# A change to a kernel

A Trainium2 kernel in raw Bass. Each change is traced through the code before it is run; then its result is given, and at the end why.

## The inputs

From the reference program:

~~~python
kernel_name = 'mk_early_fusion_d1_tok_img768_r4_0cab35'
~~~

The reference program's inputs, by name, type and shape:

~~~text
x: float32 [4, 3, 96, 96]
txt: float32 [4, 512, 192]
L0_tok_W: float32 [192, 768]
L0_tok_b: float32 [192]
L0_tok_class_token: float32 [1, 192]
L0_tok_pos_embedding: float32 [37, 192]
L0_attn_w_qkv: float32 [192, 576]
L0_attn_b_qkv: float32 [576]
L0_attn_w_out: float32 [192, 192]
L0_attn_b_out: float32 [192]
L0_attn_w_mem: float32 [192, 192]
L0_attn_b_mem: float32 [192]
L0_attn_memory: float32 [1, 64, 192]
L0_ffn_router_w: float32 [8, 192]
L0_ffn_w1: float32 [8, 192, 768]
L0_ffn_w2: float32 [8, 768, 192]
~~~

## The kernel

This version passes the check below. Parts that the changes do not touch are left out, as marked.

~~~python
from contextlib import ExitStack
import concourse.bass as bass
from concourse import mybir
from concourse.alu_op_type import AluOpType as ALU
F32 = mybir.dt.float32
BF16 = mybir.dt.bfloat16
U32 = mybir.dt.uint32
I32 = mybir.dt.int32
F32R = mybir.dt.float32r
ACT = mybir.ActivationFunctionType
AX = mybir.AxisListType.X
P = 128
B = 4
D = 192
DL = D - P
H, HD = 12, 16
NPATCH = 36
NIMG = NPATCH + 1
NTXT = 512
T = NIMG + NTXT
TT = 5
NT = B * TT
# ... lines 23 to 25 left out
GH = 4
G = H // GH
# ... lines 28 to 32 left out
QC = 183
NC = T // QC
VW = 32
NE, DFF, TOPK = 8, 768, 2
FC = DFF // P
SLOT_TILES = (B * T * TOPK + NE * (P - 1)) // P
EXP_TILES = (B * T + P - 1) // P
# ... lines 40 to 46 stand in the diff
R = 3
PB = 4
C_ID, C_TRI, C_ONE = 0, P, 2 * P
C_PREF = 3 * P
C_TAU = C_PREF + NE
C_K = C_TAU + SLOT_TILES
# ... lines 53 to 69 stand in the diff
        "rstd": 2.0, "ln2": 0.3, "ln2T": 0.3, "router": 0.4, "whi": 2.0, "wload": 0.5}
LAG = 0.21
MODE = 0.11
# ... lines 73 to 84 left out
def needs(s):
    kind, i = s[0], s[1]
    batch = G * NC * TT
# ... lines 88 to 114 left out
    if kind == "value":
        return [("exp", i)] + ([("keep", i // TT - 1)] if i % TT == 0 and i else [])
    if kind == "keep":
        b = i // (G * NC)
# ... lines 119 to 126 stand in the diff
    if kind == "ln2":
        return [("rstd", i // TT)]
    return [(before[kind], i)] if kind in before else []
class Clocks:
# ... lines 131 to 133 left out
        self.at = {("refined", 0): 0.0}
    def on(self, engine, cost, ready=0.0):
        self.now[engine] = max(self.now[engine], ready) + cost
        return self.now[engine]
    def ready(self, s):
        when = 0.0
        for k in needs(s):
            if k not in self.at:
                return None
            if not (s[0] == "score" and k[0] == "value"):
                when = max(when, self.at[k])
        return when
    def idle(self, s):
        when, i = self.ready(s), s[1]
# ... lines 148 to 155 left out
    def issue(self, s):
        kind, i, at, on = s[0], s[1], self.at, self.on
        when, end, done = self.ready(s), None, None
# ... lines 159 to 174 left out
        elif kind in ("ln1", "ln2"):
# ... lines 176 to 178 left out
        elif kind in ("xT", "attT", "ln2T"):
# ... lines 180 to 182 left out
        elif kind in ("qk", "v"):
# ... lines 184 to 213 left out
        elif kind == "rstd":
            at[s] = on("DVE", 0.9, on("ACT", 3.2, on("DVE", 0.25)))
# ... lines 216 to 224 stand in the diff
def plan():
    front = lambda b: [("ln1", b * TT), ("ln1", b * TT + 1), ("xT", b * TT)] + [s for t in range(TT + 1) for s in (
# ... lines 227 to 231 left out
    merge = lambda b: [s for t in range(TT + 2) for s in (
# ... lines 233 to 235 left out
    gate = lambda b: [("rstd", b)] + [s for t in range(TT + 2) for s in (
# ... lines 237 to 239 left out
    units, NG = TT * NC, B * G
    scores, values, images, maxes, rest, loads, weights = streams = [[] for _ in range(7)]
    def spread(stream, stages, start, end):
        cost = [WORK.get(s[0], 0.1) for s in stages]
        done = 0.0
        for s, c in zip(stages, cost):
            stream.append((start + (end - start) * (done + c / 2) / sum(cost), s))
            done += c
# ... lines 248 to 255 left out
    spread(images, [s for b in range(1, B) for s in [("img", b)] + [("moments", b * TT + t) for t in range(TT)]] +
           [("first", 1)], -20.0, -12.0)
# ... lines 258 to 262 left out
    for b in range(B):
        at = b * G * units
        if b + 1 < B:
            spread(rest, front(b + 1), at, at + units * (1 + PHASE) - LEAD)
# ... lines 267 to 278 stand in the diff
        due = min(x for x, _, _ in first)
        choice = [(clocks.idle(s) + PULL * (x - due), x, n, s) for x, n, s in first
                  if x <= due + AHEAD and clocks.idle(s) is not None]
        _, _, n, s = min(choice)
# ... lines 283 to 291 stand in the diff
        "maxT": "A", "norm": "D", "attT": "A", "proj": "D", "ln2T": "A", "router": "D", "rank": "DD"}
def ring_plan():
    place, drains, count = {}, [], {"A": 0, "D": 0}
    for s in [("mem",), ("img", 0), ("memT",)] + ORDER + [("rank",)]:
        for part, who in enumerate(JOBS.get(s[0], "")):
# ... lines 297 to 301 left out
def build(nc, a, out):
    ctx = ExitStack()
    sb = lambda name, shape, dt=F32: ctx.enter_context(nc.sbuf_tensor(name, shape, dt))
    sem = lambda name: ctx.enter_context(nc.semaphore(name))
    with ctx:
        cst = sb("cst", [P, C_N])
        ident, tri, ones = cst[:, C_ID:C_ID + P], cst[:, C_TRI:C_TRI + P], cst[:, C_ONE:C_ONE + P]
        identb = sb("identb", [P, P], BF16)
# ... lines 310 to 316 stand in the diff
        xl = ctx.enter_context(top("xl", [P, 2, 2 * P], F32R))
        yb = ctx.enter_context(top("yb", [P, 2, D]))
        hg = ctx.enter_context(top("hg", [P, 2, DFF]))
        hTh = ctx.enter_context(top("hTh", [P, 2, DFF], F32R))
        hTl = ctx.enter_context(top("hTl", [P, 2, DFF], F32R))
# ... lines 322 to 346 left out
        oh = sb("oh", [P, 2, NT, NE])
        w8 = sb("w8", [P, NT, NE])
        w8b = sb("w8b", [P, NT, NE])
        posn = sb("posn", [P, NT, NE])
        both = sb("both", [P, NT, NE])
        m12 = sb("m12", [P, 2, NT])
# ... lines 353 to 371 stand in the diff
        row1 = sb("row1", [P, SLOT_TILES])
# ... lines 373 to 379 stand in the diff
            for sl in range(2):
                qst.append(asb(f"qst{sl}", [P, H, T], BF16))
                kst.append(asb(f"kst{sl}", [P, H, KEYS], BF16))
                val.append(asb(f"val{sl}", [P, 6, H, VW]))
                if sl == 0:
                    qk = asb("qk", [P, 2, 2 * D])
# ... lines 386 to 403 stand in the diff
        ring = [rings[:, i, :] for i in range(R)]
        swap = nc.dram_tensor("parts_transposed", (B, 2 * D, 3, KEYS), BF16, kind="Internal").ap()
# ... lines 406 to 412 stand in the diff
        s_dr = {"A": sem("s_drain_act"), "D": sem("s_drain_dve")}
        s_chain = sem("s_chain")
        s_achain = sem("s_achain")
        s_const = sem("s_const")
        s_var, s_r0 = sem("s_var"), sem("s_r0")
        s_xn = sem("s_xn")
# ... lines 419 to 422 left out
        s_swap = sem("s_swap_stored")
        s_load = [sem(f"s_stacked_group{j}") for j in range(G)]
        s_neg = sem("s_neg")
        s_mrow = sem("s_mrow")
        s_moff = sem("s_moff")
        s_score, s_exp, s_value, s_keep = sem("s_score"), sem("s_exp"), sem("s_value"), sem("s_keep")
        s_att = sem("s_att")
        s_ln2 = sem("s_ln2")
        s_shift, s_p = sem("s_shift"), sem("s_p")
# ... lines 432 to 438 stand in the diff
        s_mx, s_mxT = sem("s_slot_xT_ps"), sem("s_slot_xT")
        s_h, s_g, s_hTp = sem("s_hidden"), sem("s_gelu"), sem("s_hiddenT_ps")
        s_hThi, s_hT = sem("s_hiddenT_high"), sem("s_hiddenT")
        s_y, s_ysum, s_ysb = sem("s_y"), sem("s_y_sum"), sem("s_y_sbuf")
        s_acc = sem("s_accumulated")
        W = DFF // 2
        N_CONST = 14
        def bank(key):
            return ring[PLACE[key] % R]
        def job_free(eng, key):
            k = PLACE[key] - R
            if k >= 0:
                who, n = DRAINS[k]
                eng.wait_ge(s_dr[who], n)
        def job_done(eng, key):
            eng.wait_ge(s_ring, PLACE[key] + 1)
# ... lines 455 to 460 stand in the diff
        @block.sync
        def _(sp):
            sp.dma_start(cst[:], a["cst"]).then_inc(ld_cst, 16)
            def load(dst, src, done):
                sp.dma_start(dst[0][:], a[src][0:P, :]).then_inc(done, 16)
                sp.dma_start(dst[1][:], a[src][P:P + dst[1].shape[0], :]).then_inc(done, 16)
# ... lines 467 to 485 left out
            for s in ORDER:
# ... lines 487 to 509 left out
                elif s[0] == "ln2":
# ... lines 511 to 514 left out
                    sp.wait_ge(s_ln2, i + 1)
                    sp.dma_start(out[r:r + n, :], h_all[0:n, i, :]).then_inc(s_hst, 16)
                    sp.dma_start(xrow[r:r + n, 0:D], xn[0:n, i, :]).then_inc(s_xst, 16)
# ... lines 518 to 533 stand in the diff
                (v[:], 0.0), (v[:, 0:TT - 1, :, HD:HD + 1], 1.0),
                (v[0:NIMG, TT - 1:TT, :, HD:HD + 1], 1.0), (v[MEM:P, TT:TT + 1, :, HD:HD + 1], 1.0))] + [
                     (xT[1][DL:DL + 1, :, :], 1.0), (qk[0:MEM, 0, 0:D], 0.0), (mv[:], 1.0), (mx[:], 0.0),
                     (mt[:], 0.0), (logit[:], 0.0)]
            for k, (dst, v) in enumerate(fills):
                pool.memset(dst, v).then_inc(s_const, 1)
                pool.wait_ge(s_const, k + 1)
            steps = [0]
            def link(ins):
# ... lines 543 to 548 stand in the diff
                    _, i, step = s
                    n = rows_of(i % TT)
                    high, middle, low = (qkp[0:n, i % 2, part, :] for part in range(3))
# ... lines 552 to 556 left out
                    else:
                        link(pool.tensor_copy(middle, rest[0:n, :]))
                        link(pool.tensor_tensor(low, rest[0:n, :], middle, ALU.subtract))
# ... lines 560 to 597 stand in the diff
                pool.wait_ge(s_ysb, i + 1)
                if i == 0:
                    pool.wait_ge(s_hst, 16 * (NT + 1))
# ... lines 601 to 607 left out
        def _(act):
# ... lines 609 to 642 left out
            for s in ORDER:
# ... lines 644 to 681 left out
                elif kind == "score":
                    n = s[1]
                    act.wait_ge(s_score, n + 1)
                    if n >= PB:
                        act.wait_ge(s_value, n - PB + 1)
                    act.activation(pr[:, n % PB], psS[:, n % 2, :, 0:2 * QC], ACT.Exp, scale=HD ** -0.5).then_inc(s_exp, 1)
                elif kind == "keep":
                    c = s[1]
                    g, q = divmod(c, NC)
                    b = g // G
# ... lines 692 to 698 stand in the diff
                    act.activation(w8b[:], w8[:], ACT.Exp).then_inc(s_p, 1)
# ... lines 700 to 721 stand in the diff
                act.wait_ge(s_h, i + 1)
                act.wait_ge(s_hTp, i - 1) if not isinstance(i, int) or i >= 2 else None
                act.activation(hg[:, cur, :].rearrange("p (a f) -> p a f", a=2), psS[:, cur, :, 0:W], ACT.Gelu_apprx_tanh).then_inc(s_g, 1)
            def high(i, cur):
                act.wait_ge(s_hTp, i + 1)
                act.wait_ge(s_y, i - 1) if not isinstance(i, int) or i >= 2 else None
                for half in range(2):
                    act.activation(hTh[:, cur, half * W:(half + 1) * W], ring[1 + half][:, 0:W], ACT.Copy).then_inc(s_hThi, 1)
            def result(i, cur):
                act.wait_ge(s_ysum, i + 1)
                act.wait_ge(s_acc, 16 * i - 16) if not isinstance(i, int) or i >= 2 else None
# ... lines 733 to 738 stand in the diff
                    gelu(i + 1, 1 - cur)
# ... lines 740 to 749 left out
        def _(pe):
# ... lines 751 to 784 left out
            for s in ORDER:
# ... lines 786 to 854 left out
                elif kind == "value":
# ... lines 856 to 873 left out
                    ins.then_inc(s_value, 1)
                elif kind == "norm":
                    l = s[2]
                    if t == 0:
                        pe.wait_ge(s_keep, (b + 1) * G * NC)
# ... lines 879 to 885 stand in the diff
                    job_free(pe, s + (0,))
                    transpose2(bank(s + (0,)), att[0:n, i % 2, :], n).then_inc(s_ring, 1)
                elif kind == "proj":
                    drained(pe, ("attT", i, 0))
                    job_free(pe, s + (0,))
                    group(bank(s + (0,))[0:n, 0:D], [(xT[k][:, i % 2, 0:n], wout[k][:]) for k in range(2)]).then_inc(s_ring, 1)
                elif kind == "ln2T":
                    pe.wait_ge(s_ln2, i + 1)
                    job_free(pe, s + (0,))
                    transpose2(bank(s + (0,)), xn[0:n, i, :], n).then_inc(s_ring, 1)
                elif kind == "router":
                    drained(pe, ("ln2T", i, 0))
                    job_free(pe, s + (0,))
# ... lines 899 to 913 stand in the diff
                return pe.value_load(tex[0:1, bass.ds(i, 1)], min_val=0, max_val=NE - 1)
            def slot_T(i, cur, pair, down_next=False):
                pe.wait_ge(s_mxT, 1) if isinstance(i, int) and i == 1 else None
                pe.wait_ge(s_x[cur], 16 * (pair + 1))
                pe.transpose(ring[0][:, 0:P], mx_in[:, cur, 0:P], ident)
                if down_next:
                    pe.wait_ge(s_hT, 2 * i - 3)
# ... lines 921 to 932 stand in the diff
                for c in range(FC):
                    ins = pe.transpose(ring[1 + c // 3][:, (c % 3) * P:(c % 3 + 1) * P], hg[:, cur, c * P:(c + 1) * P], ident)
                ins.then_inc(s_hTp, 1)
            def down(i, cur, e):
# ... lines 937 to 950 stand in the diff
            up(0, 0, load_expert(0))
# ... lines 952 to 957 stand in the diff
                    e, e2 = load_expert(i), load_expert(i + 2)
                    slot_T(i + 2, u, pair + 1, True)
# ... lines 960 to 969 left out
        def _(dve):
            steps = [0]
            def link(ins):
                steps[0] += 1
                ins.then_inc(s_chain, 1)
                dve.wait_ge(s_chain, steps[0])
# ... lines 976 to 1080 left out
                    dve.tensor_tensor(prod[0:n, l], src[:, :, :, 0:HD], r, ALU.mult).then_inc(s_dr["D"], 1)
# ... lines 1082 to 1091 left out
                    dve.tensor_tensor(h_all[0:n, i, :], bank(s + (0,))[0:n, 0:D], h_all[0:n, i, :], ALU.add).then_inc(s_dr["D"], 1)
# ... lines 1093 to 1102 left out
                    dve.tensor_copy(logit[0:n, i, :], bank(s + (0,))[0:n, 0:NE]).then_inc(s_dr["D"], 1)
            drained(dve, ("router", NT - 1, 0))
            wide = lambda x: x.rearrange("p (i o) -> p i o", o=1).to_broadcast([P, NT, NE])
            pref = cst[:, C_PREF:C_PREF + NE].rearrange("p (o e) -> p o e", o=1).to_broadcast([P, NT, NE])
            work = logit
            for c in range(2):
# ... lines 1109 to 1114 left out
                if c == 0:
                    link(dve.tensor_scalar(w8b[:], oh[:, 0], -3.0e38, None, ALU.mult))
# ... lines 1117 to 1202 stand in the diff
                dve.tensor_copy(xh[:, cur, :], ring[0][:, 0:2 * P]).then_inc(s_xh, 1)
                dve.wait_ge(s_xh, i + 1)
                dve.tensor_tensor(xl[:, cur, :], ring[0][:, 0:2 * P], xh[:, cur, :], ALU.subtract).then_inc(s_mxT, 1)
            def low(i, cur):
                for half in range(2):
                    cols = slice(half * W, (half + 1) * W)
# ... lines 1209 to 1211 left out
            def total(i, cur):
# ... lines 1213 to 1232 left out
def kernel(x, txt, L0_tok_W, L0_tok_b, L0_tok_class_token, L0_tok_pos_embedding, L0_attn_w_qkv, L0_attn_b_qkv,
# ... lines 1234 to 1243 left out
    patchT = np.zeros((PC, P, B, NIMG), x.dtype)
    patchT[:, :, :, 1:] = pt.reshape(PC, P, B, NPATCH)
# ... lines 1246 to 1255 stand in the diff
    cst[0, C_SEL] = 1
    cst[1, C_SEL + 1:C_SEL + NIMG] = 1
# ... lines 1258 to 1266 stand in the diff
    mem = f(L0_attn_memory)[0]
    arrays = {
# ... lines 1269 to 1284 left out
    ins, aps = {}, {}
# ... lines 1286 to 1293 left out
~~~

## The check

Each version is built for the chip and then run in the instruction-level simulator with its race detector on. The run must end, and the outputs must be finite and agree with the reference within bounds. A version can fail by a data race, a semaphore race, a deadlock, NaN or inf, wrong values, a read of memory that it has not written, or a refusal by the build. The simulator fills memory that was never written with NaN and refuses most reads of bytes that still belong to an earlier tile.

## Change 1, to the kernel above

~~~diff
--- before.py
+++ after.py
@@ -40,7 +40,8 @@
 EPS = 1e-5
 NROWS = B * T + P
 HOTS = 10
-SW = 1536
+STEP = 1.5 * P * 2.0 ** 23
+SW = 1152
 Q_PARTS, K_PARTS = (0, 0, 0, 1, 1, 2), (0, 1, 2, 0, 1, 0)
 QKC = 2 * D // P
 CHUNKS_OF = ((0, 2), (2, 3))
@@ -53,17 +54,18 @@
 C_VALID = C_K + EXP_TILES
 C_SEL = C_VALID + NT
 C_ROW = C_SEL + NIMG
-C_EMPTY = C_ROW + NT
+C_EMPTY = C_ROW + 2 * NT
 C_COL = C_EMPTY + 1
 C_N = C_COL + P
 def rows_of(t):
     return P if t < TT - 1 else NIMG
-def weight_chunks():
-    cuts = lambda n: [(c, min(SW, n - c)) for c in range(0, n, SW)]
-    return [(w, c, n) for w, total in (("w1a", NE * DFF), ("w1b", NE * DFF), ("w2", NE * FC * D))
-            for c, n in cuts(total)]
-CHUNKS = weight_chunks()
-EARLY = 4
+WEIGHTS = ("w1a", "w1b", "w2")
+CHUNKS = [(e, w) for e in range(NE) for w in WEIGHTS]
+A_HIGH, A_LOW, B_BOTH, W2 = 0, DFF, 2 * DFF, 3 * DFF
+EW = W2 + FC * 2 * D
+EARLY = 11
+BEFORE = 15
+EARLY_DFF = 3 * 3
 LEAD = 16
 PHASE = 0.42
 WORK = {"xT": 0.3, "qk": 1.3, "v": 0.7, "split": 0.75, "stack": 0.5, "max": 0.8, "norm": 0.8, "attT": 0.3, "proj": 1.4,
@@ -119,8 +121,10 @@
         return [("value", i * TT + TT - 1)] + ([("att", (b - 1) * TT - 1)] if b >= 2 else [])
     if kind == "norm":
         return [("keep", (i // TT + 1) * G * NC - 1)] + ([("turned", i - 2)] if i >= 2 and s[2] else [])
-    if kind == "whi" and i == 0:
-        return [("value", (B - 1) * batch - 1), ("load", B - 1, G - 1)]
+    if kind == "wload":
+        return [("value", (B - 1) * batch - 1), ("load", B - 1, G - 1)] + ([("att", (B - 1) * TT - 1)] if i >= EARLY_DFF else [])
+    if kind == "whi":
+        return [("landed", i)]
     before = {"attT": "att", "proj": "attT", "ln2": "rstd", "ln2T": "ln2", "router": "ln2T"}
     if kind == "rstd":
         return [("proj", i * TT + TT - 1)]
@@ -216,9 +220,9 @@
         elif kind == "router":
             done = on("DVE", 0.2, end)
         elif kind == "whi":
-            on("ACT", 1.46)
+            on("ACT", (0.81, 1.62, 1.15)[i % 3], when)
         elif kind == "wload":
-            on("SP", 0.5)
+            at[("landed", i)] = on("SP", 0.5, when) + 5.0
         if done is not None and span(s) is not None and kind not in ("score", "value"):
             self.free[slot] = done
         at.setdefault(s, when)
@@ -267,12 +271,10 @@
             loads += [(at + units * (1 + PHASE) - LEAD + 3.0 * j, ("load", b + 1, j)) for j in range(G)]
         if b > 0:
             spread(rest, merge(b - 1) + gate(b - 1), at + (units * (1 + PHASE) - LEAD if b + 1 < B else 0), at + G * units)
-    w = list(range(EARLY))
-    early = [("wload", k) for k in w[:2]]
-    for k in w:
-        early += [("whi", k)] + ([("wload", k + 2)] if k + 2 in w else [])
-    early += [("wload", EARLY), ("wload", EARLY + 1)]
-    spread(weights, early, (NG - G) * units + 1, NG * units)
+    early = [("wload", k) for k in range(EARLY_DFF)] + [("whi", k) for k in range(EARLY_DFF)]
+    spread(weights, early, (NG - G) * units + 1, (NG - 1) * units)
+    spread(weights, [("wload", k) for k in range(EARLY_DFF, EARLY)] + [("whi", k) for k in range(EARLY_DFF, EARLY)],
+           (NG - 1) * units, NG * units - 4)
     order, clocks, head = [], Clocks(), [0] * len(streams)
     while any(h < len(x) for h, x in zip(head, streams)):
         first = [(x[h][0], n, x[h][1]) for n, (h, x) in enumerate(zip(head, streams)) if h < len(x)]
@@ -283,9 +285,8 @@
         clocks.issue(s)
         order.append(s)
         head[n] += 1
-    late = [[("whi", k)] + ([("wload", k + 2)] if k + 2 < len(CHUNKS) else []) for k in range(EARLY, len(CHUNKS))]
-    order += sum(late[0:2], []) + merge(B - 1) + sum(late[2:4], []) + gate(B - 1)
-    order += sum(late[4:5], []) + [("gates",)] + sum(late[5:], [])
+    order += merge(B - 1) + gate(B - 1) + [("gates",)] + [("wload", k) for k in range(EARLY, len(CHUNKS))]
+    order += [("whi", k) for k in range(EARLY, len(CHUNKS))]
     return order
 ORDER = plan()
 JOBS = {"img": "D", "mem": "AA", "memT": "AA", "xT": "A", "qk": "A", "v": "A", "stack": "A", "max": "D",
@@ -310,7 +311,8 @@
         top = lambda name, shape, dt=F32: nc.sbuf_tensor(name, shape, dt, side="right")
         with top("rows", [P, 2, NT, D]) as rows:
             h_all, xn = rows[:, 0], rows[:, 1]
-        with top("hot", [P, 2, HOTS, P], F32R) as hot, top("sel", [P, 2, HOTS, 3, SLOT_TILES], F32R) as sel:
+        with (top("first_slots", [P, 3 * 2 * 2 * P]), top("hot", [P, 2 * NT, P], BF16) as hot,
+              top("at", [P, 2 * NT, SLOT_TILES], BF16) as at, top("sel", [P, 2, HOTS, 3, SLOT_TILES], BF16) as sel):
             pass
         mx_in = ctx.enter_context(top("mx_in", [P, 2, 2 * P]))
         xh = ctx.enter_context(top("xh", [P, 2, 2 * P], F32R))
@@ -353,19 +355,23 @@
         dd = sb("dd", [P, NT])
         gsum = sb("gsum", [P, NT])
         gw = sb("gw", [P, 2, NT])
-        pre = sb("pre", [P, 2, NT + 1, NE])
+        upto = sb("upto", [P, NE, NT])
+        keep = sb("keep", [P, NE, NT])
+        one8 = sb("one8", [P, NE])
+        colb = sb("colb", [P, P], BF16)
+        taub = sb("taub", [P, SLOT_TILES], BF16)
+        rowb = sb("rowb", [P, NT, 2], BF16)
+        picked = sb("picked", [P, 2, NT, NE])
         cmp = sb("cmp", [P, NE, EXP_TILES])
         nt_e = sb("nt_e", [P, NE])
-        end = sb("end", [P, 2, NE])
+        end = sb("end", [P, NE])
         base = sb("base", [P, NE])
         slotf = sb("slotf", [P, 2, NT])
-        slot = sb("slot", [P, 2, NT], I32)
-        within_i = sb("within_i", [P, 2, NT], I32)
-        tile_i = sb("tile_i", [P, 2, NT], I32)
-        within = sb("within", [P, 2, NT])
-        tile = sb("tile", [P, 2, NT])
-        weights = sb("weights", [P, 2, NT, 3], F32R)
-        at = sb("at", [P, HOTS, SLOT_TILES])
+        near = sb("near", [P, 2, NT])
+        within = sb("within", [P, 2, NT], BF16)
+        tile = sb("tile", [P, 2, NT], BF16)
+        gparts = sb("gparts", [P, 2, NT, 3], BF16)
+        grest = sb("grest", [P, 2, 2, NT])
         tcmp = sb("tcmp", [P, SLOT_TILES, NE])
         texf = sb("texf", [P, SLOT_TILES])
         tex = sb("tex", [P, SLOT_TILES], I32)
@@ -373,7 +379,7 @@
         rowf = sb("rowf", [P, SLOT_TILES])
         row = sb("row", [P, SLOT_TILES], U32)
         gate_of = sb("gate_of", [P, SLOT_TILES])
-        stage = sb("stage", [P, 2, SW])
+        stage = sb("stage", [P, 2, SW], F32R)
         with ExitStack() as attention:
             asb = lambda name, shape, dt=F32: attention.enter_context(nc.sbuf_tensor(name, shape, dt))
             qst, kst, val = [], [], []
@@ -386,18 +392,17 @@
                     qkp = asb("qk_parts", [P, 2, 3, 2 * D], BF16)
                     rest = asb("rest", [P, 2 * D])
                     partsT = asb("partsT", [P, QKC, 3, KEYS], BF16)
+                    oT = [asb("oT0", [P, G, 2, T])]
             mx = asb("mx", [P, 2, TT, GH])
             mt = asb("mt", [P, 2, TT, GH, 2])
             mp = asb("mp", [P, 2, TT, GH, 4], BF16)
             mrow = asb("mrow", [MROW + 8, T], BF16)
             pr = asb("pr", [P, PB, 2, 2 * QC])
-            oT = asb("oT", [P, 2, G, 2, T])
+            oT.append(asb("oT1", [P, G, 2, T]))
             rec = asb("rec", [P, 2, G, GH])
             prod = asb("prod", [P, 2, G, GH, HD])
             att = asb("att", [P, 2, D])
-        w1a = [sb("w1a_high", [P, NE * DFF], F32R), sb("w1a_low", [P, NE * DFF], F32R)]
-        w1b = sb("w1b", [P, NE * DFF], F32R)
-        w2 = sb("w2", [P, NE * FC, 2, D], F32R)
+        wts = sb("wts", [P, NE, EW], F32R)
         psS = ctx.enter_context(nc.psum_tensor("psS", [P, 2, 2, 512], F32))
         psO = ctx.enter_context(nc.psum_tensor("psO", [P, 512], F32))
         rings = ctx.enter_context(nc.psum_tensor("rings", [P, R, 512], F32))
@@ -406,7 +411,8 @@
         xrow = nc.dram_tensor("normalised", (NROWS, 2 * P), F32, kind="Internal").ap()
         ld_cst, ld_img, ld_first, ld_txt, ld_qkv, ld_mem, ld_out = (sem(n) for n in (
             "ld_cst", "ld_img", "ld_first_txt", "ld_txt", "ld_qkv", "ld_mem", "ld_out"))
-        ld_w = [sem("ld_weights_even"), sem("ld_weights_odd")]
+        ld_w = [sem(f"ld_weights_up{e}") for e in range(NE)]
+        ld_w2 = [sem(f"ld_weights_down{e}") for e in range(NE)]
         s_whi, s_wlo = sem("s_weights_high"), sem("s_weights_low")
         s_hst, s_xst = sem("s_residual_stored"), sem("s_normalised_stored")
         s_ring = sem("s_ring")
@@ -432,7 +438,7 @@
         s_hot = sem("s_hot")
         s_onehot = sem("s_onehot")
         s_list = sem("s_list")
-        s_route = sem("s_route")
+        s_route, s_gates = sem("s_route"), sem("s_gates")
         s_half = sem("s_y_half")
         s_xh = sem("s_slot_xT_high")
         s_x = [sem("s_slot_x_even"), sem("s_slot_x_odd")]
@@ -455,6 +461,12 @@
         def drained(eng, key):
             who, n = DRAINS[PLACE[key]]
             eng.wait_ge(s_dr[who], n)
+        def expert_part(k):
+            e, w = CHUNKS[k]
+            blocks = wts[:, e, W2:EW].rearrange("p (x l d) -> p x l d", l=2, d=D)
+            return {"w1a": (wts[:, e, A_HIGH:A_HIGH + DFF], wts[:, e, A_LOW:A_LOW + DFF]),
+                    "w1b": (wts[0:DL, e, B_BOTH:W2], wts[DL:P, e, B_BOTH:W2]),
+                    "w2": (blocks[:, :, 0, :], blocks[:, :, 1, :])}[w]
         def split_done(eng, i, step):
             eng.wait_ge(*((s_split, 2 * i + step + 1) if i < TT else (s_split_pool, 2 * (i - TT) + step + 1)))
         block = ctx.enter_context(nc.Block())
@@ -518,16 +530,26 @@
                     sp.dma_start(xrow[r:r + n, D:2 * P], xn[0:n, i, P:D]).then_inc(s_xst, 16)
                 elif s[0] == "wload":
                     k = s[1]
-                    w, c, n = CHUNKS[k]
-                    if k >= 2:
-                        sp.wait_ge(s_wlo, k - 1)
+                    e, w = CHUNKS[k]
+                    if k == 0:
+                        sp.wait_ge(s_value, (B - 1) * G * NC * TT)
+                        split_done(sp, NT - 1, 1)
+                        sp.wait_ge(s_swap, 16 * B)
+                    elif k == EARLY_DFF:
+                        sp.wait_ge(s_att, (B - 1) * TT)
+                    elif k == EARLY:
+                        sp.wait_ge(s_value, B * G * NC * TT)
+                    elif k == 3 * (NE - 2) + 2:
+                        job_done(sp, ("attT", NT - 1, 0))
+                    raw = expert_part(k)
                     if w == "w1b":
-                        for half in range(2):
-                            sp.dma_start(stage[half * DL:(half + 1) * DL, k % 2, 0:n],
-                                         a["w1"][P:D, c:c + n]).then_inc(ld_w[k % 2], 16)
+                        for dst in raw:
+                            sp.dma_start(dst.bitcast(F32), a["w1"][P:D, e * DFF:(e + 1) * DFF]).then_inc(ld_w[e], 16)
+                    elif w == "w1a":
+                        sp.dma_start(raw[1].bitcast(F32), a["w1"][0:P, e * DFF:(e + 1) * DFF]).then_inc(ld_w[e], 16)
                     else:
-                        src = a["w1"][0:P, c:c + n] if w == "w1a" else a["w2"][:, c:c + n]
-                        sp.dma_start(stage[:, k % 2, 0:n], src).then_inc(ld_w[k % 2], 16)
+                        sp.dma_start(raw[1].bitcast(F32), a["w2"][:, e * FC * D:(e + 1) * FC * D].rearrange(
+                            "p (x d) -> p x d", d=D)).then_inc(ld_w2[e], 16)
         @block.gpsimd
         def _(pool):
             fills = [f for v in val for f in (
@@ -543,6 +565,18 @@
                 steps[0] += 1
                 ins.then_inc(s_pchain, 1)
                 pool.wait_ge(s_pchain, steps[0])
+            def low_part(k):
+                e, w = CHUNKS[k]
+                high, low = expert_part(k)
+                pool.wait_ge(s_whi, k + 1)
+                if w == "w1b":
+                    high = stage[DL:P, e % 2, 0:DFF]
+                for x in range(3):
+                    part = slice(x * DFF // 3, (x + 1) * DFF // 3) if w != "w2" else slice(x * FC // 3, (x + 1) * FC // 3)
+                    at_part = (slice(None), part) if w != "w2" else (slice(None), part, slice(None))
+                    ins = pool.tensor_tensor(low[at_part], low[at_part].bitcast(F32), high[at_part], ALU.subtract)
+                ins.then_inc(s_wlo, 1)
+                pool.wait_ge(s_wlo, k + 1)
             split_done(pool, TT - 1, 1)
             for s in ORDER:
                 if s[0] == "split" and s[1] >= TT:
@@ -560,38 +594,23 @@
                     pool.sem_inc(s_split_pool, 1)
                 elif s[0] == "whi":
                     k = s[1]
-                    w, c, n = CHUNKS[k]
-                    pool.wait_ge(s_whi, k + 1)
-                    if w == "w2":
-                        blocks = n // D
-                        cuts = [blocks * x // 3 for x in range(4)]
-                        for x0, x1 in zip(cuts, cuts[1:]):
-                            block = w2[:, c // D + x0:c // D + x1]
-                            ins = pool.tensor_tensor(block[:, :, 1, :],
-                                                     stage[:, k % 2, x0 * D:x1 * D].rearrange("p (x d) -> p x d", d=D),
-                                                     block[:, :, 0, :], ALU.subtract)
-                    else:
-                        for x in range(0, n, n // 3):
-                            cols = slice(c + x, c + x + n // 3)
-                            if w == "w1b":
-                                ins = pool.tensor_tensor(w1b[DL:P, cols], stage[DL:P, k % 2, x:x + n // 3], w1b[DL:P, cols],
-                                                         ALU.subtract)
-                            else:
-                                ins = pool.tensor_tensor(w1a[1][:, cols], stage[:, k % 2, x:x + n // 3], w1a[0][:, cols],
-                                                         ALU.subtract)
-                    ins.then_inc(s_wlo, 1)
-                    pool.wait_ge(s_wlo, k + 1)
+                    if k < BEFORE:
+                        low_part(k)
             def gather(i):
                 pool.indirect_dma_start(
                     out=mx_in[:, i % 2, :], out_offset=None, in_=xrow,
                     in_offset=bass.IndirectOffsetOnAxis(ap=row[:, i:i + 1], axis=0)).then_inc(s_x[i % 2], 16)
             pool.wait_ge(s_xst, 16 * (2 * NT + 1))
             pool.wait_ge(s_route, 1)
-            for i in range(4):
-                if i >= 2:
-                    pool.wait_ge(s_mx, i - 1)
+            for i in range(2):
                 gather(i)
+            for k in range(BEFORE, len(CHUNKS)):
+                low_part(k)
             for i in range(SLOT_TILES):
+                if i == 0:
+                    for x in (2, 3):
+                        pool.wait_ge(s_mx, x - 1)
+                        gather(x)
                 if i + 4 < SLOT_TILES:
                     pool.wait_ge(s_mx, i + 3)
                     gather(i + 4)
@@ -692,7 +711,7 @@
                     act.wait_ge(s_value, (c + 1) * TT)
                     if b >= 2:
                         act.wait_ge(s_att, (b - 1) * TT)
-                    act.activation(oT[:, b % 2, g % G, :, q * QC:(q + 1) * QC],
+                    act.activation(oT[b % 2][:, g % G, :, q * QC:(q + 1) * QC],
                                    psO[:, 0:2 * QC].rearrange("p (l q) -> p l q", l=2), ACT.Copy).then_inc(s_keep, 1)
                 elif kind == "gates":
                     act.wait_ge(s_shift, 2)
@@ -700,22 +719,19 @@
                     act.activation(gw[:, 1, :], dd[:], ACT.Exp).then_inc(s_p, 1)
                 elif kind == "whi":
                     k = s[1]
-                    w, c, n = CHUNKS[k]
-                    act.wait_ge(ld_w[k % 2], 16 * sum(2 if CHUNKS[x][0] == "w1b" else 1 for x in range(k % 2, k + 1, 2)))
-                    if k == 0:
-                        act.wait_ge(s_value, (B - 1) * G * NC * TT)
-                        split_done(act, NT - 1, 1)
-                        act.wait_ge(s_swap, 16 * B)
-                    elif k == EARLY:
-                        act.wait_ge(s_value, B * G * NC * TT)
-                    elif k == len(CHUNKS) - 2:
-                        job_done(act, ("attT", NT - 1, 0))
-                    if w == "w2":
-                        act.activation(w2[:, c // D:(c + n) // D, 0, :],
-                                       stage[:, k % 2, 0:n].rearrange("p (x d) -> p x d", d=D), ACT.Copy).then_inc(s_whi, 1)
+                    e, w = CHUNKS[k]
+                    high, low = expert_part(k)
+                    if w == "w1a":
+                        act.wait_ge(ld_w[e], 16 * 3)
+                    elif w == "w2":
+                        act.wait_ge(ld_w2[e], 16)
+                    if w == "w1b":
+                        if e >= 2:
+                            act.wait_ge(s_wlo, 3 * (e - 2) + 2)
+                        act.activation(stage[DL:P, e % 2, 0:DFF], low.bitcast(F32), ACT.Copy)
+                        act.activation(high, high.bitcast(F32), ACT.Copy).then_inc(s_whi, 1)
                     else:
-                        dst = w1a[0] if w == "w1a" else w1b
-                        act.activation(dst[:, c:c + n], stage[:, k % 2, 0:n], ACT.Copy).then_inc(s_whi, 1)
+                        act.activation(high, low.bitcast(F32), ACT.Copy).then_inc(s_whi, 1)
                 elif kind == "rstd":
                     power(s[1] * TT, (s[1] + 1) * TT, s[1] + 3)
             def gelu(i, cur):
@@ -733,6 +749,8 @@
                 act.activation(yb[:, cur, :], ysum[:, cur, :], ACT.Copy, scale=gate_of[:, bass.ds(i, 1)]).then_inc(s_ysb, 1)
             def item(i, cur):
                 high(i, cur)
+                if isinstance(i, int) and i == 1:
+                    act.wait_ge(s_gates, 1)
                 if not isinstance(i, int) or i >= 1:
                     result(i - 1, 1 - cur)
                 if not isinstance(i, int) or i + 1 < SLOT_TILES:
@@ -879,7 +897,7 @@
                     job_free(pe, s + (0,))
                     for g in range(G):
                         ins = pe.transpose(bank(s + (0,))[0:n, g * P:(g + 1) * P],
-                                           oT[:, b % 2, g, l, t * P:t * P + n], ident)
+                                           oT[b % 2][:, g, l, t * P:t * P + n], ident)
                     ins.then_inc(s_ring, 1)
                 elif kind == "attT":
                     pe.wait_ge(s_att, i + 1)
@@ -899,15 +917,23 @@
                     group(bank(s + (0,))[0:n, 0:NE],
                           [(xT[0][:, i % 2, 0:n], wr[0][:]), (xT[1][0:DL, i % 2, 0:n], wr[1][:])]).then_inc(s_ring, 1)
             pe.wait_ge(s_hot, 1)
-            for c, m in enumerate((tri, ones)):
+            for c, (m, counted) in enumerate(((tri, both[:]), (ones, both[:].rearrange("p i e -> p e i")))):
                 job_free(pe, ("rank", c))
-                pe.matmul(bank(("rank", c))[:, 0:NT * NE], m, both[:].rearrange("p i e -> p (i e)"),
-                          start=True, stop=True).then_inc(s_ring, 1)
+                dst = bank(("rank", c))[:, 0:NT * NE].rearrange("p (x y) -> p x y", y=(NE, NT)[c])
+                pe.matmul(dst, m, counted, start=True, stop=True).then_inc(s_ring, 1)
             pe.wait_ge(s_keep, B * G * NC)
             for q in range(2 * NT // HOTS):
                 pe.wait_ge(s_onehot, q + 1)
                 for j in range(HOTS):
-                    ins = pe.matmul(psO[:, 0:3 * SLOT_TILES], hot[:, q % 2, j, :], sel[:, q % 2, j].rearrange("p c t -> p (c t)"),
+                    for x in range(2):
+                        ins = pe.matmul(psO[:, 0:SLOT_TILES], hot[:, q * HOTS + j, :], sel[:, q % 2, j, x, :],
+                                        start=(q + j + x == 0), stop=(q == 2 * NT // HOTS - 1 and j == HOTS - 1 and x == 1))
+                ins.then_inc(s_list, 1)
+            for q in range(2 * NT // HOTS):
+                pe.wait_ge(s_onehot, 2 * NT // HOTS + q + 1)
+                for j in range(HOTS):
+                    ins = pe.matmul(psO[:, SLOT_TILES:4 * SLOT_TILES], hot[:, q * HOTS + j, :],
+                                    sel[:, q % 2, j].rearrange("p c t -> p (c t)"),
                                     start=(q + j == 0), stop=(q == 2 * NT // HOTS - 1 and j == HOTS - 1))
                 ins.then_inc(s_list, 1)
             def load_expert(i):
@@ -921,12 +947,13 @@
                 pe.transpose(ring[0][:, P:2 * P], mx_in[:, cur, P:2 * P], ident).then_inc(s_mx, 1)
             def up(i, cur, e):
                 pe.wait_ge(s_mxT, i + 1)
+                pe.wait_ge(s_wlo, 3 * e + 3)
+                part = lambda off: wts[:, bass.ds(e, 1), off:off + W].rearrange("p o n -> p (o n)")
                 for half in range(2):
-                    cols = bass.ds(e * DFF + half * W, W)
+                    a_high, a_low, b_both = (part(x + half * W) for x in (A_HIGH, A_LOW, B_BOTH))
                     ins = group(psS[:, cur, half, 0:W],
-                                [(xh[:, cur, 0:P], w1a[0][:, cols]), (xl[:, cur, 0:P], w1a[0][:, cols]),
-                                 (xh[:, cur, 0:P], w1a[1][:, cols]),
-                                 (xh[:, cur, P:2 * P], w1b[:, cols]), (xl[:, cur, P:2 * P], w1b[:, cols])])
+                                [(xh[:, cur, 0:P], a_high), (xl[:, cur, 0:P], a_high), (xh[:, cur, 0:P], a_low),
+                                 (xh[:, cur, P:2 * P], b_both), (xl[:, cur, P:2 * P], b_both)])
                 ins.then_inc(s_h, 1)
             def hidden_T(i, cur):
                 pe.wait_ge(s_g, i + 1)
@@ -937,14 +964,13 @@
                 for c in range(FC):
                     if c == FC // 2:
                         pe.wait_ge(s_hT, 2 * i + 2)
-                    block, rows_c = bass.ds(e * FC + c, 1), slice(c * P, (c + 1) * P)
-                    wide = (psO[:, 0:2 * D], hTh[:, cur, rows_c], w2[:, block].rearrange("p x l d -> p (x l d)"))
-                    narrow = (psO[:, 0:D], hTl[:, cur, rows_c], w2[:, block, 0, :].rearrange("p x d -> p (x d)"))
+                    rows_c, w0 = slice(c * P, (c + 1) * P), W2 + c * 2 * D
+                    wide = (psO[:, 0:2 * D], hTh[:, cur, rows_c], wts[:, bass.ds(e, 1), w0:w0 + 2 * D].rearrange("p o n -> p (o n)"))
+                    narrow = (psO[:, 0:D], hTl[:, cur, rows_c], wts[:, bass.ds(e, 1), w0:w0 + D].rearrange("p o n -> p (o n)"))
                     for x in ((wide, narrow) if c == 0 else (narrow, wide)):
                         ins = pe.matmul(*x, start=(c == 0 and x is wide), stop=(c == FC - 1 and x is wide))
                 ins.then_inc(s_y, 1)
             pe.wait_ge(s_route, 1)
-            pe.wait_ge(s_wlo, len(CHUNKS))
             for c in range(2):
                 drained(pe, ("rank", c))
             slot_T(0, 0, 0)
@@ -952,6 +978,7 @@
             slot_T(1, 1, 0)
             hidden_T(0, 0)
             up(1, 1, load_expert(1))
+            pe.wait_ge(s_gates, 1)
             with pe.Fori(0, SLOT_TILES // 2 - 1) as pair:
                 for u in range(2):
                     i = 2 * pair + u
@@ -1117,86 +1144,85 @@
                     link(dve.tensor_tensor(posn[:], logit[:], w8b[:], ALU.add))
                     work = posn
             valid = cst[:, C_VALID:C_VALID + NT]
-            for c in range(2):
-                link(dve.tensor_tensor(oh[:, c], oh[:, c], wide(valid), ALU.mult))
+            pair = lambda x: x.rearrange("p (c i e) -> p c i e", c=1, e=NE).to_broadcast([P, 2, NT, NE])
+            link(dve.tensor_tensor(oh[:], oh[:], valid.rearrange("p (c i e) -> p c i e", c=1, e=1).to_broadcast([P, 2, NT, NE]), ALU.mult))
             dve.tensor_tensor(both[:], oh[:, 0], oh[:, 1], ALU.add).then_inc(s_hot, 1)
             dve.tensor_tensor(w8[:], logit[:], wide(m12[:, 0, :]), ALU.subtract).then_inc(s_shift, 1)
             dve.tensor_tensor(dd[:], m12[:, 1, :], m12[:, 0, :], ALU.subtract).then_inc(s_shift, 1)
+            dve.memset(one8[:], 1.0).then_inc(s_chain, 1)
+            steps[0] += 1
+            link(dve.memset(keep[:], 1.0))
+            dve.memset(keep[:, :, 0:1], 0.0).then_inc(s_chain, 1)
+            dve.tensor_copy(colb[:], cst[:, C_COL:C_COL + P]).then_inc(s_chain, 1)
+            dve.tensor_copy(taub[:], cst[:, C_TAU:C_TAU + SLOT_TILES]).then_inc(s_chain, 1)
+            steps[0] += 3
+            link(dve.tensor_copy(rowb[:].rearrange("p i w -> p (i w)"), cst[:, C_ROW:C_ROW + 2 * NT]))
             job_done(dve, ("rank", 0))
             job_done(dve, ("rank", 1))
             rank = bank(("rank", 0))[:, 0:NT * NE].rearrange("p (i e) -> p i e", e=NE)
-            total = bank(("rank", 1))[:, 0:NT * NE].rearrange("p (i e) -> p i e", e=NE)
-            link(dve.memset(pre[:, :, 0:1, :], 0.0))
-            link(dve.tensor_copy(pre[:, 0, 1:NT + 1, :], total))
-            cur, step = 0, 1
-            while step < NT:
-                dve.tensor_copy(pre[:, 1 - cur, 1:1 + step, :], pre[:, cur, 1:1 + step, :]).then_inc(s_chain, 1)
-                steps[0] += 1
-                link(dve.tensor_tensor(pre[:, 1 - cur, 1 + step:NT + 1, :], pre[:, cur, 1 + step:NT + 1, :],
-                                       pre[:, cur, 1:NT + 1 - step, :], ALU.add))
-                cur, step = 1 - cur, 2 * step
-            count = pre[:, cur, NT:NT + 1, :].rearrange("p o e -> p e o").to_broadcast([P, NE, EXP_TILES])
+            link(dve.tensor_tensor_scan(upto[:].rearrange("p e i -> p (e i)"), keep[:].rearrange("p e i -> p (e i)"),
+                                        bank(("rank", 1))[:, 0:NT * NE], 0.0, ALU.mult, ALU.add))
+            link(dve.tensor_tensor(posn[:], rank, upto[:].rearrange("p e i -> p i e"), ALU.add))
+            count = upto[:, :, NT - 1:NT].to_broadcast([P, NE, EXP_TILES])
             kk = cst[:, C_K:C_K + EXP_TILES].rearrange("p (o k) -> p o k", o=1).to_broadcast([P, NE, EXP_TILES])
             link(dve.tensor_tensor(cmp[:], count, kk, ALU.is_gt))
             link(dve.tensor_reduce(nt_e[:], cmp[:], AX, ALU.add))
-            link(dve.tensor_copy(end[:, 0, :], nt_e[:]))
-            u, step = 0, 1
-            while step < NE:
-                dve.tensor_copy(end[:, 1 - u, 0:step], end[:, u, 0:step]).then_inc(s_chain, 1)
+            link(dve.tensor_tensor_scan(end[:], one8[:], nt_e[:], 0.0, ALU.mult, ALU.add))
+            link(dve.tensor_tensor(base[:], end[:], nt_e[:], ALU.subtract))
+            link(dve.scalar_tensor_tensor(out=posn[:], in0=base[:].rearrange("p (o e) -> p o e", o=1).to_broadcast([P, NT, NE]),
+                                          scalar=float(P), in1=posn[:], op0=ALU.mult, op1=ALU.add))
+            link(dve.tensor_tensor(picked[:], oh[:], pair(posn[:].rearrange("p i e -> p (i e)")), ALU.mult))
+            link(dve.tensor_reduce(slotf[:], picked[:], AX, ALU.add))
+            link(dve.tensor_scalar(near[:], slotf[:], 0.5 - P / 2, STEP, ALU.add, ALU.add))
+            link(dve.tensor_scalar(tile[:], near[:], -STEP, None, ALU.add))
+            link(dve.scalar_tensor_tensor(out=within[:], in0=near[:], scalar=-STEP, in1=slotf[:], op0=ALU.add, op1=ALU.subtract))
+            dve.wait_ge(s_hst, 16 * (NT + 1))
+            dve.wait_ge(s_xst, 16 * (2 * NT + 1))
+            for q in range(2 * NT // HOTS):
+                c, i = divmod(q * HOTS, NT)
+                cols = slice(q * HOTS, (q + 1) * HOTS)
+                column = lambda x, n: x[:, c, i:i + HOTS].rearrange("p (j o) -> p j o", o=1).to_broadcast([P, HOTS, n])
+                along = lambda x, n: x[:].rearrange("p (o s) -> p o s", o=1).to_broadcast([P, HOTS, n])
+                dve.tensor_tensor(hot[:, cols], along(colb, P), column(within, P), ALU.is_equal).then_inc(s_chain, 1)
                 steps[0] += 1
-                link(dve.tensor_tensor(end[:, 1 - u, step:NE], end[:, u, step:NE], end[:, u, 0:NE - step], ALU.add))
-                u, step = 1 - u, 2 * step
-            link(dve.tensor_tensor(base[:], end[:, u, :], nt_e[:], ALU.subtract))
-            link(dve.tensor_scalar(base[:], base[:], float(P), None, ALU.mult))
-            link(dve.tensor_tensor(posn[:], rank, pre[:, cur, 0:NT, :], ALU.add))
-            link(dve.tensor_tensor(posn[:], posn[:], base[:].rearrange("p (o e) -> p o e", o=1).to_broadcast([P, NT, NE]), ALU.add))
-            for c in range(2):
-                link(dve.tensor_tensor(both[:], oh[:, c], posn[:], ALU.mult))
-                link(dve.tensor_reduce(slotf[:, c, :], both[:], AX, ALU.add))
-            link(dve.tensor_copy(slot[:], slotf[:]))
-            tau = cst[:, C_TAU:C_TAU + SLOT_TILES].rearrange("p (t o) -> p t o", o=1).to_broadcast([P, SLOT_TILES, NE])
-            ends = end[:, u, :].rearrange("p (o e) -> p o e", o=1).to_broadcast([P, SLOT_TILES, NE])
-            link(dve.tensor_tensor(tcmp[:], tau, ends, ALU.is_ge))
-            link(dve.tensor_reduce(texf[:], tcmp[:], AX, ALU.add))
-            link(dve.tensor_scalar(texf[:], texf[:], float(NE - 1), None, ALU.min))
-            link(dve.tensor_copy(tex[:], texf[:]))
-            dve.sem_inc(s_dr["D"], 2)
-            link(dve.tensor_scalar(within_i[:], slot[:], P - 1, None, ALU.bitwise_and))
-            link(dve.tensor_scalar(tile_i[:], slot[:], P.bit_length() - 1, None, ALU.logical_shift_right))
-            link(dve.tensor_copy(within[:], within_i[:]))
-            link(dve.tensor_copy(tile[:], tile_i[:]))
+                link(dve.tensor_tensor(at[:, cols], along(taub, SLOT_TILES), column(tile, SLOT_TILES), ALU.is_equal))
+                if q >= 2:
+                    dve.wait_ge(s_list, q - 1)
+                x = at[:, cols].rearrange("p j (o t) -> p j o t", o=1).to_broadcast([P, HOTS, 2, SLOT_TILES])
+                y = rowb[:, i:i + HOTS].rearrange("p j (w o) -> p j w o", o=1).to_broadcast([P, HOTS, 2, SLOT_TILES])
+                dve.tensor_tensor(sel[:, q % 2, :, 0:2], x, y, ALU.mult).then_inc(s_onehot, 1)
+            taus = cst[:, C_TAU:C_TAU + SLOT_TILES].rearrange("p (t o) -> p t o", o=1).to_broadcast([P, SLOT_TILES, NE])
+            link(dve.tensor_scalar(base[:], end[:], float(P), None, ALU.mult))
+            ends = base[:].rearrange("p (o e) -> p o e", o=1).to_broadcast([P, SLOT_TILES, NE])
             dve.wait_ge(s_p, 2)
             link(dve.tensor_reduce(gsum[:], w8b[:], AX, ALU.add))
             link(dve.reciprocal(gw[:, 0, :], gsum[:]))
             link(dve.tensor_tensor(gw[:, 1, :], gw[:, 1, :], gw[:, 0, :], ALU.mult))
-            for c in range(2):
-                weight = weights[:, c].rearrange("p i w -> p w i")
-                link(dve.tensor_tensor(gw[:, c, :], gw[:, c, :], valid, ALU.mult))
-                dve.tensor_copy(weight[:, 0, :], cst[:, C_ROW:C_ROW + NT])
-                link(dve.tensor_copy(weight[:, 1, :], gw[:, c, :]))
-                link(dve.tensor_tensor(weight[:, 2, :], gw[:, c, :], weight[:, 1, :], ALU.subtract))
-            dve.wait_ge(s_hst, 16 * (NT + 1))
-            dve.wait_ge(s_xst, 16 * (2 * NT + 1))
+            link(dve.tensor_tensor(gw[:], gw[:], valid.rearrange("p (c i) -> p c i", c=1).to_broadcast([P, 2, NT]), ALU.mult))
+            link(dve.tensor_copy(gparts[:, :, :, 0], gw[:]))
+            link(dve.tensor_tensor(grest[:, 0], gw[:], gparts[:, :, :, 0], ALU.subtract))
+            link(dve.tensor_copy(gparts[:, :, :, 1], grest[:, 0]))
+            link(dve.tensor_tensor(gparts[:, :, :, 2], grest[:, 0], gparts[:, :, :, 1], ALU.subtract))
+            dve.wait_ge(s_list, 2 * NT // HOTS)
+            link(dve.tensor_scalar(row1[:], psO[:, 0:SLOT_TILES], 0.0, cst[:, C_EMPTY:C_EMPTY + 1], ALU.is_equal, ALU.mult))
+            link(dve.scalar_tensor_tensor(out=rowf[:], in0=psO[:, 0:SLOT_TILES], scalar=-1.0, in1=row1[:], op0=ALU.add, op1=ALU.add))
+            dve.tensor_copy(row[:], rowf[:]).then_inc(s_route, 1)
+            link(dve.tensor_tensor(tcmp[:], taus, ends, ALU.is_ge))
+            link(dve.tensor_reduce(texf[:], tcmp[:], AX, ALU.add))
+            link(dve.tensor_scalar(texf[:], texf[:], float(NE - 1), None, ALU.min))
+            dve.tensor_copy(tex[:], texf[:]).then_inc(s_dr["D"], 2)
             for q in range(2 * NT // HOTS):
                 c, i = divmod(q * HOTS, NT)
-                if q >= 2:
-                    dve.wait_ge(s_list, q - 1)
-                column = lambda x, n: x[:, c, i:i + HOTS].rearrange("p (j o) -> p j o", o=1).to_broadcast([P, HOTS, n])
-                col = cst[:, C_COL:C_COL + P].rearrange("p (o s) -> p o s", o=1).to_broadcast([P, HOTS, P])
-                dve.tensor_tensor(hot[:, q % 2], col, column(within, P), ALU.is_equal)
-                taus = cst[:, C_TAU:C_TAU + SLOT_TILES].rearrange("p (o t) -> p o t", o=1).to_broadcast([P, HOTS, SLOT_TILES])
-                link(dve.tensor_tensor(at[:], taus, column(tile, SLOT_TILES), ALU.is_equal))
-                x = at[:].rearrange("p j (o t) -> p j o t", o=1).to_broadcast([P, HOTS, 3, SLOT_TILES])
-                y = weights[:, c, i:i + HOTS].rearrange("p j (w o) -> p j w o", o=1).to_broadcast([P, HOTS, 3, SLOT_TILES])
-                link(dve.tensor_tensor(sel[:, q % 2], x, y, ALU.mult))
-                dve.sem_inc(s_onehot, 1)
-            dve.wait_ge(s_list, 2 * NT // HOTS)
-            link(dve.tensor_copy(gate_of[:], psO[:, 2 * SLOT_TILES:3 * SLOT_TILES]))
-            link(dve.tensor_tensor(gate_of[:], psO[:, SLOT_TILES:2 * SLOT_TILES], gate_of[:], ALU.add))
-            link(dve.tensor_scalar(row1[:], psO[:, 0:SLOT_TILES], 0.0, cst[:, C_EMPTY:C_EMPTY + 1], ALU.is_equal, ALU.mult))
-            link(dve.scalar_tensor_tensor(out=rowf[:], in0=psO[:, 0:SLOT_TILES], scalar=-1.0, in1=row1[:], op0=ALU.add, op1=ALU.add))
-            link(dve.tensor_copy(row[:], rowf[:]))
-            dve.sem_inc(s_route, 1)
+                dve.wait_ge(s_list, 2 * NT // HOTS + q - 1) if q >= 2 else None
+                x = at[:, q * HOTS:(q + 1) * HOTS].rearrange("p j (o t) -> p j o t", o=1).to_broadcast([P, HOTS, 3, SLOT_TILES])
+                y = gparts[:, c, i:i + HOTS].rearrange("p j (w o) -> p j w o", o=1).to_broadcast([P, HOTS, 3, SLOT_TILES])
+                dve.tensor_tensor(sel[:, q % 2], x, y, ALU.mult).then_inc(s_onehot, 1)
+            dve.wait_ge(s_list, 2 * (2 * NT // HOTS))
+            gate_ps = lambda w: psO[:, (w + 1) * SLOT_TILES:(w + 2) * SLOT_TILES]
+            link(dve.tensor_copy(gate_of[:], gate_ps(2)))
+            for w in (1, 0):
+                link(dve.tensor_tensor(gate_of[:], gate_ps(w), gate_of[:], ALU.add))
+            dve.sem_inc(s_gates, 1)
             def slot_T(i, cur):
                 dve.wait_ge(s_mx, i + 1)
                 dve.wait_ge(s_h, i - 1) if not isinstance(i, int) or i >= 2 else None
@@ -1246,10 +1272,10 @@
     with_row = lambda w, row: np.concatenate([w, row.reshape(1, -1)], 0)
     cst = np.zeros((P, C_N), np.float32)
     cst[:, C_ID:C_ID + P] = np.eye(P)
-    cst[:, C_TRI:C_TRI + P] = np.triu(np.ones((P, P)), 1)
+    cst[:, C_TRI:C_TRI + P] = np.triu(np.ones((P, P)), 1) - 1
     cst[:, C_ONE:C_ONE + P] = 1
     cst[:, C_PREF:C_PREF + NE] = NE - np.arange(NE)
-    cst[:, C_TAU:C_TAU + SLOT_TILES] = np.arange(SLOT_TILES)
+    cst[:, C_TAU:C_TAU + SLOT_TILES] = P * np.arange(SLOT_TILES)
     cst[:, C_K:C_K + EXP_TILES] = P * np.arange(EXP_TILES)
     for i in range(NT):
         cst[0:rows_of(i % TT), C_VALID + i] = 1
@@ -1258,9 +1284,11 @@
     for i in range(NT):
         b, t = divmod(i, TT)
         r = np.arange(rows_of(t))
-        cst[r, C_ROW + i] = b * T + (NIMG + t * P if t < TT - 1 else 0) + r + 1
+        row = b * T + (NIMG + t * P if t < TT - 1 else 0) + r + 1
+        cst[r, C_ROW + 2 * i] = row // 256 * 256
+        cst[r, C_ROW + 2 * i + 1] = row % 256
     cst[:, C_EMPTY] = B * T + np.arange(P) + 1
-    cst[:, C_COL:C_COL + P] = np.arange(P)
+    cst[:, C_COL:C_COL + P] = -np.arange(P)
     koff = np.zeros((KM - KQ, KEYS), np.float32)
     koff[0:2, 0:KEYS - MEM] = 1
     koff[2:4, KEYS - MEM:KEYS] = 1
~~~

### Trace

1. Hunks in order.
- Constants: `STEP`, `SW`=1152, doubled `C_ROW`, `CHUNKS` now (expert, weight), `EW`=4608, `EARLY`=11, `BEFORE`=15, `EARLY_DFF`=9.
- Plan: `wload`/`whi` needs, "landed" times, new order.
- Top memory: `first_slots`, `hot`, `at`, `sel` over `rows`.
- Routing buffers; `stage` F32R; `oT` split in two; one `wts`.
- Semaphores `ld_w[e]`, `ld_w2[e]`, `s_gates`.
- SP loads straight into `wts`; Pool `low_part` and gather order; ACT `whi`.
- PE: rank, two list passes, per-expert wait in `up`, `down`.
- DVE routing rewritten with scans and rounding; host constants.

2. Arithmetic. Is floor by `STEP` right? `STEP` = 1.5·2^30, where fp32 spacing is 128. Slot 0 gives -63.5, rounding to 0; slot 127 gives 63.5, to 0; slot 128 gives 64.5, to 128. So `tile` is 128·index and `within` is minus the remainder. The largest tile, 41·128, has six significant bits, exact in bf16. `colb` holds -s and `taub` 128·t, so both compares match. `row` splits into at most 2048 and at most 255, also exact.

3. Rank. `np.triu(...,1) - 1` makes matmul 0 yield exclusive rank minus the tile's total. `upto` is an inclusive scan, so `rank + upto` is the exclusive position. The scan restarts because `keep[:, :, 0:1]` is 0, and matmul 1 writes (e, i) order through `counted`, matching `upto` [P,8,20]. `count` reads i=19. `end` is an inclusive scan of `nt_e`; `base` is exclusive and enters times 128. Later `base` becomes `end`·128 against `C_TAU`=128·t, still the same comparison. Padding rows have `oh`=0 and land on slot 0, but `C_ROW` and the gate are 0 there. This closes.

4. Top memory, bytes from the top. `rows` is 2·20·192·4 = 30720. `first_slots` is 6144, exactly `mx_in`+`xh`+`xl`. `hot` 10240, `at` 3360, `sel` 5040 bring the total to 24784, inside `rows`. Can gather(0) overwrite hot data while the gate pass runs? It writes `mx_in`, under `first_slots` only. DVE waits `s_hst` 16·21 and `s_xst` 16·41 before the first `hot` write. `hg` lies over `hot`, but gelu(0) waits `s_h`, incremented by `up(0)`, which follows both list passes on PE; the Trainium skill's tensor page says matmuls start and complete in program order. Closed.

5. List passes. First pass: q=2 waits `s_list`≥1 before rewriting `sel[:,0]`; q=3 waits 2. After `s_list`≥4, DVE reads `psO[:, 0:42]`. Does PE's second group write the same bank then? It waits `s_onehot`≥5, and that increment follows the linked reads on DVE. Second pass q=2 waits `s_list`≥5, q=3 waits 6. Its `start` clears only bits, as the PSUM page has it, and the first group is finished. DVE reads columns 42..167 after `s_list`≥8; `down(0)` writes `psO` only after `pe.wait_ge(s_gates, 1)`. No bank meeting remains.

6. `tex`: `.then_inc(s_dr["D"], 2)` sits on a compute instruction. Are the drain counts right? "rank" has two D drains, so 2 is the count, and PE waits both before `value_load`. Whether an increment of 2 is legal is less sure: the overview of the Trainium skill says compute semaphores increment by 1, while the old line used `dve.sem_inc(..., 2)`. No printed builder line refuses it; some H risk stays.

7. Space. `wts` is 8·4608·4 = 147456 bytes, equal to old 3·24576 + 73728. `stage` shrinks by 3072 and the old `at`, `weights`, `pre` vanish. `oT` is only split. No growth of note.

8. Weights over attention memory. Experts are 18432 bytes each. Before `oT0` stand qst 13176, kst 24·KEYS, val 9216, qk+parts+rest 9216, partsT 18·KEYS: 31608 + 42·KEYS. Three experts end at 55296, so KEYS≥564 keeps them below `oT0`. KEYS and MEM are in left-out lines. `koff[2:4, KEYS - MEM:KEYS]` suggests KEYS is at least 549+MEM. A Pool memset starts at partition MEM, making 32 or more plausible; this is not proved.

9. Waits for k=0..8: `s_value` 135 (batches 0..2), the last split, and `s_swap` 64. These cover qst0, kst0, val0, the parts and partsT, as batch 3 uses slot 1. For k=9,10, bytes 55296..64512 meet `oT0`; SP waits `s_att`≥15, so batch 2's norms are consumed, and batch 3 uses `oT[1]`. From k=11, `s_value` 180 covers slot 1.

10. Could k=19 touch `oT1` before the `attT` wait at k=20? Bytes up to 119808 may reach it. The late `wload`s follow `merge(B - 1) + gate(B - 1)` in ORDER, though, and SP waits `s_ln2` for the last tile there. That lies behind proj, attT and the last norm. Closed.

11. Split data. w1a: DMA fills low, ACT waits `ld_w[e]`≥48 (1+2 transfers) and rounds into high, Pool subtracts in place. All three loads precede the whi in ORDER: 0..8 first, then 9,10, then 11..23. w1b: ACT rounds the upper half into `stage[DL:P, e % 2]`, then the lower half in place; Pool uses `stage`. For e=2 ACT waits `s_wlo`≥2, Pool's use of k=1; for e=7, ≥17. w2 waits its own semaphore.

12. Cycles. ACT's k=22 needs Pool's k=16, after `s_route` and gathers 0,1. `s_route` needs ACT's gates, issued before late whi. Pool's k=15..23 need only ACT. PE's `up` needs at most `s_wlo`=24, reached without `s_mx`. Then gather(2) waits `s_mx`≥1 and gather(3) ≥2, which slot_T(0) and slot_T(1) supply. PE holds slot_T(1) behind up(0), which Pool has already released. No cycle.

13. `up` waits `3 * e + 3` with e from a register. `s_wlo` is incremented by Pool alone, in chunk order, so the value names every chunk of that expert. ACT and Pool may still write later experts, disjoint from the bytes read. `down` for that expert follows its `up`. The size-1 `p o n -> p (o n)` merge has a strided equivalent in the old narrow `w2` operand.

14. Gates: result(0) reads `gate_of` after `s_gates`, and PE's down(0) waits for it too. New reads have writers: `sel`'s third plane is first read in pass two, after all three are written.

15. Forecast: no certain fault. The riskiest access is the direct DMA over attention memory, closed by the waits at k=0, `EARLY_DFF` and the late ORDER. Residual risk is B if KEYS is small, then H at the increment of 2. A pass is expected.

Verdict before the run: it passes the check (chance of passing: 75 in 100).

### Result

The version failed with a data race.

~~~text
RaceCondition: Serialization hazard (Pool instruction with Q7 core 4 reading SBUF partitions 64-79 then Pool instruction with Q7 core 0 reading SBUF partitions 64-79): the earlier instruction completes at semaphore $164 >= 16 and engine Pool has only waited for $164 >= 0 when the current instruction issues; two Q7 cores both reading, or both writing, the same 16 SBUF partitions at the same time can corrupt data and hang the Pool engine (seen on trn2 hardware). Make the Pool engine wait for the earlier instruction's completion before it issues the current one.
Earlier instruction:
I-721 :  PL DMACopy out=[dt.float32@mx_in_set:[[512, 128], [1, 256]]] in=[dt.float32@normalised_set:[[256, 2324], [1, 256]], dt.uint32@row_set:[[42, 128], [1, 1]], R[Pool_last_index_719]] queue=qPoolDynamic mode=Copy oob_is_err=True cce_op=AluOpType.bypass single_packet=False ant_dge_precooked=False  update:S[s_slot_x_even]+=16
Current instruction:
I-731 :  PL TensorTensor wait:S[s_weights_high]>=17 out=[dt.float32r@wts_set+2383872:[[36864, 64], [1, 256]]] in=[dt.float32@wts_set+2383872:[[36864, 64], [1, 256]], dt.float32r@stage_set+148608:[[2304, 64], [1, 256]]] op=AluOpType.subtract 
~~~

## Trying a fix

The earlier instruction is `gather(0)`: its completion raises `s_slot_x_even`, semaphore $164, by 16. The current one waits `s_weights_high`>=17, so it is `low_part(16)`, chunk (5, "w1b"), on partitions 64 to 127. A Pool compute instruction counts its cores from the operand's start partition, so core 0 reads partitions 64-79, which core 4 reads for the gather. The change issues gathers 0 and 1 and then loops over `range(BEFORE, len(CHUNKS))`; no wait there covers the gathers, since `s_whi` and `s_wlo` order only the weights. The repair can supply completion of both gathers, on `s_x[0]` and `s_x[1]`, before a "w1b" chunk. Waiting at that chunk keeps the early gathers and leaves chunk 15 beside them. Chunks 19 and 22 have the same slip.

~~~diff
--- before.py
+++ after.py
@@ -606,4 +606,7 @@
                 gather(i)
             for k in range(BEFORE, len(CHUNKS)):
+                if CHUNKS[k][1] == "w1b":
+                    for x in range(2):
+                        pool.wait_ge(s_x[x], 16)
                 low_part(k)
             for i in range(SLOT_TILES):
~~~

Each of the two semaphores has had one gather when chunk 16 is reached, so 16 is the full count. Gathers 2 and 3 are issued after this loop, so their increments follow the waits. Gathers 0 and 1 need nothing later from Pool, so no cycle arises, and no memory is added. The waits repeated at chunks 19 and 22 already hold. The remaining risk is a fault hidden in the expert loop, chiefly its waits from a register. Chance of passing: 84 in 100.

The patched version passed the check.

The run confirms that waiting for both gathers before chunk 16 removes the hazard; the patched version was not run on a chip. The patch cures the fault: each core's row read is complete before the shifted subtract starts. It gives up overlap of gathers 0 and 1 with chunks 16 to 23 and keeps it for chunk 15. The waits at chunks 19 and 22 add no order. The printed code shows no other place to mend.

## Why change 1 failed

The deciding rule is the message's: two Q7 cores must not both read, or both write, the same 16 partitions at once. The Trainium skill's GPSIMD page supplies the ordering half: consecutive Pool instructions are no barrier between cores. Before the change these subtracts stood in the ORDER loop, ahead of the gathers. By the message, seen on trn2 hardware, a chip can suffer corrupt data or a hang.

The trace in hindsight. Step 12 went wrong by omission. It treated "after `s_route` and gathers 0,1" only as a link in a possible cycle and never asked whether the gathers had completed when `low_part` began. Step 11 described `w1b` ("Pool uses `stage`") without noting that `DL:P` starts at partition 64, which shifts the core map. Both were printed: the `BEFORE` loop directly after the gathers, and `expert_part`.

The wait that ends each chunk, `pool.wait_ge(s_wlo, k + 1)`, was in the kernel before and `low_part` keeps it, but it orders only a subtract before what follows it. It says nothing of a gather issued earlier.

Step 15's choice of riskiest access, the weight DMA over attention memory, missed this place, and its "no certain fault" was false. The doubts of steps 6 and 8 (the increment of 2, the size of KEYS) concern lines that the patched version also contains, so the check raised neither.

To carry over. When two Pool instructions, a gather included, can be in flight together, work out which Q7 core reads or writes each group of 16 partitions in each; a Pool compute instruction counts its cores from its operand's start partition. Where different cores would both read, or both write, the same 16 partitions, Pool must wait for the earlier instruction's completion before it issues the later one.
